# A change to a kernel

A Trainium2 kernel in Tile for eight cores. Each change is traced through the code before it is run; then its result is given, and at the end why.

## The inputs

From the reference program:

~~~python
kernel_name = 'mk_prb_d2_jaxref_r8_179cee'
~~~

The reference program's inputs, by name, type and shape, before any split over the cores:

~~~text
L0_attn_x: bfloat16 [4, 1024, 128]
L0_attn_w_kv_down: bfloat16 [128, 128]
L0_attn_w_kv_up: bfloat16 [128, 2048]
L0_attn_w_q: bfloat16 [128, 1024]
L0_attn_w_out: bfloat16 [1024, 128]
L0_ffn_w_gate: bfloat16 [352, 128]
L0_ffn_w_up: bfloat16 [352, 128]
L0_ffn_w_down: bfloat16 [128, 352]
L1_attn_wq: bfloat16 [128, 128]
L1_attn_bq: bfloat16 [128]
L1_attn_wk: bfloat16 [128, 128]
L1_attn_bk: bfloat16 [128]
L1_attn_wv: bfloat16 [128, 128]
L1_attn_bv: bfloat16 [128]
L1_attn_wo: bfloat16 [128, 128]
L1_attn_bo: bfloat16 [128]
L1_attn_rel_bias: bfloat16 [32, 16]
L1_ffn_W1: bfloat16 [512, 128]
L1_ffn_b1: bfloat16 [512]
L1_ffn_W2: bfloat16 [128, 512]
L1_ffn_b2: bfloat16 [128]
~~~

## The kernel

This version passes the check below.

~~~python
import numpy as np
from concourse import bass, mybir
from concourse.libnrt import (
    PhysicalAddress,
    get_dma_mask_from_physical,
    logical_to_physical_core_id,
    TRN2_NUM_CORES_PER_NODE as NODE,
)
AF = mybir.ActivationFunctionType
ALU = mybir.AluOpType
AX = mybir.AxisListType
F32, F16, BF, U32, I32 = (mybir.dt.float32, mybir.dt.float16, mybir.dt.bfloat16, mybir.dt.uint32, mybir.dt.int32)
GROUPS = [list(range(8))]
NEG = -1.0e30
S8 = float(np.sqrt(8.0))
EXPMASK = 0x7F800000
SHIFT = 25.0
RC_HI, RC_LO = 1e27, 1e-35
def input_shard_spec():
    b = ("core_a", "core_b")
    return {
        "L0_attn_x": (b, None, None),
        "L0_attn_w_q": (None, "hbm"),
        "L0_attn_w_out": ("hbm", None),
        "L0_ffn_w_gate": ("hbm", None),
        "L0_ffn_w_up": ("hbm", None),
        "L0_ffn_w_down": (None, "hbm"),
    }
def _phys(arm, rank):
    base = arm.logical - arm.logical % 8
    return logical_to_physical_core_id((base + rank) % NODE, arm.node_id_4, trn_type="TRN2")
def _route(arm, dst_rank):
    pd = _phys(arm, dst_rank)
    return dict(
        dma_engine_mask=get_dma_mask_from_physical(arm.pa.phys % NODE, pd),
        pid=PhysicalAddress.from_phys(pd).pnc,
        routing_id=arm.pa.rid,
    )
def _n_engines(arm, src, dst):
    return bin(get_dma_mask_from_physical(_phys(arm, src), _phys(arm, dst))).count("1")
def _buckets():
    r = np.arange(-127, 257)
    n = r
    nf = np.maximum(n, 1).astype(np.float32)
    large = 16 + (np.log(nf / np.float32(16)) / np.float32(np.log(8.0)) * np.float32(16)).astype(np.int32)
    large = np.minimum(large, 31)
    return np.maximum(np.where(n < 16, n, large), 0)
def kernel(tc, ins, outs):
    nc = tc.nc
    out = outs[0]
    mm = nc.tensor.matmul
    V, A, G = nc.vector, nc.scalar, nc.gpsimd
    import ml_dtypes
    eye = np.eye(128)
    kk, qq = np.meshgrid(np.arange(128), np.arange(128), indexing="ij")
    mT = np.where(kk > qq, NEG, 0.0)
    c_f32 = nc.inline_tensor(eye.astype(np.float32), name="c_eye32")
    c_f16 = nc.inline_tensor(eye.astype(np.float16), name="c_eye16")
    c_flip = nc.inline_tensor(eye[::-1].astype(np.float16), name="c_flip")
    c_bf = nc.inline_tensor(np.concatenate([eye, mT, mT.T], 1).astype(ml_dtypes.bfloat16), name="c_bf")
    sel = np.zeros((128, 8, 128))
    for p in range(2):
        for h in range(8):
            sel[64 * p + h, h, :] = 1.0
    c_sel = nc.inline_tensor(sel.astype(np.float16), name="c_sel")
    bk = _buckets()
    oh = (np.arange(32)[:, None] == bk[None, :]).astype(np.float32)
    oh[31, :] -= 1.0
    c_oh = nc.inline_tensor(oh.astype(ml_dtypes.bfloat16), name="c_oh")
    qL = np.zeros((5, 4, 4, 32))
    kL = np.zeros((5, 4, 4, 32))
    kL[0, :, :, 8] = 1.0
    for r in range(4):
        qL[1 + r, :, :, 9 + r] = S8
    qR = np.zeros((2, 5, 512))
    kR = np.zeros((5, 1024))
    qR[:, 0] = 1.0
    kR[0] = 1.0
    for r in range(3):
        qR[:, 1 + r, : 128 * (r + 1)] = 1.0
        kR[1 + r, 128 * (r + 1) : 128 * (r + 2)] = 1.0
    qR[0, 4] = 1.0
    kR[4, 512:] = 1.0
    c_qL = nc.inline_tensor(qL.reshape(5, 512).astype(np.float16), name="c_qL")
    c_kL = nc.inline_tensor(kL.reshape(5, 512).astype(np.float16), name="c_kL")
    c_qR = nc.inline_tensor(qR.reshape(10, 512).astype(np.float16), name="c_qR")
    c_kR = nc.inline_tensor(kR.astype(np.float16), name="c_kR")
    hf = np.zeros((2, 128, 1), np.float32)
    hf[1] = 1.0
    c_hf = nc.inline_tensor(hf.reshape(256, 1), name="c_hf")
    from contextlib import ExitStack
    with ExitStack() as es:
        cp = es.enter_context(tc.sbuf_pool(name="cp", bufs=1))
        wk2 = es.enter_context(tc.sbuf_pool(name="wk2", bufs=2))
        dr = es.enter_context(tc.tile_pool(name="dr", bufs=1, space=bass.MemoryType.DRAM))
        def T(shape, dt, name, tag=None):
            return cp.tile(shape, dt, name=name, tag=tag or name)
        pid_s = nc.sync.partition_id()
        h_s = pid_s % 2
        pid_v = nc.vector.partition_id()
        h_v = pid_v % 2
        xb = T([128, 8, 128], BF, "xb")
        xsrc = ins["L0_attn_x"][:, :, :].rearrange("b (t p) c -> p (b t) c", p=128)
        nc.sync.dma_start(out=xb[:, 0:4, :], in_=xsrc[:, 0:4, :])
        nc.scalar.dma_start(out=xb[:, 4:8, :], in_=xsrc[:, 4:8, :])
        id16 = T([128, 128], F16, "id16")
        nc.scalar.dma_start(out=id16[:], in_=c_f16[:, :])
        wkvd = T([128, 128], BF, "wkvd")
        nc.scalar.dma_start(out=wkvd[:], in_=ins["L0_attn_w_kv_down"][:, :])
        wq0 = T([128, 512], BF, "wq0")
        nc.scalar.dma_start(out=wq0[:], in_=ins["L0_attn_w_q"][:, :])
        wkv = T([128, 2, 512], BF, "wkv")
        wsrc = ins["L0_attn_w_kv_up"]
        nc.sync.dma_start(out=wkv[:, 0, :], in_=wsrc[:, bass.ds(h_s * 512, 512)])
        nc.sync.dma_start(out=wkv[:, 1, :], in_=wsrc[:, bass.ds(h_s * 512 + 1024, 512)])
        cbf = T([128, 3, 128], BF, "cbf")
        nc.sync.dma_start(out=cbf[:], in_=c_bf[:, :].rearrange("p (a b) -> p a b", a=3))
        idbf, mskT, mskN = cbf[:, 0, :], cbf[:, 1, :], cbf[:, 2, :]
        csel = T([128, 8, 128], F16, "csel")
        nc.sync.dma_start(out=csel[:], in_=c_sel[:, :, :])
        id32 = T([128, 128], F32, "id32")
        nc.sync.dma_start(out=id32[:], in_=c_f32[:, :])
        wgu = T([88, 4, 128], BF, "wgu")
        nc.sync.dma_start(out=wgu[:, 0:2, :], in_=ins["L0_ffn_w_gate"][:, :].rearrange("(a p) c -> p a c", p=88))
        nc.sync.dma_start(out=wgu[:, 2:4, :], in_=ins["L0_ffn_w_up"][:, :].rearrange("(a p) c -> p a c", p=88))
        wdn = T([128, 176], BF, "wdn")
        nc.sync.dma_start(out=wdn[:], in_=ins["L0_ffn_w_down"][:, :])
        wo0 = T([128, 4, 128], BF, "wo0")
        nc.sync.dma_start(out=wo0[:], in_=ins["L0_attn_w_out"][:, :].rearrange("(c p) n -> p c n", p=128))
        wl1raw = {}
        for nm in ("wq", "wk", "wv", "wo"):
            wl1raw[nm] = T([128, 128], BF, "l1" + nm)
            nc.sync.dma_start(out=wl1raw[nm][:], in_=ins["L1_attn_" + nm][:, :])
        rb = T([32, 16], BF, "rb")
        nc.sync.dma_start(out=rb[:], in_=ins["L1_attn_rel_bias"][:, :])
        coh = T([32, 384], BF, "coh")
        nc.sync.dma_start(out=coh[:], in_=c_oh[:, :])
        flip = T([128, 128], F16, "flip")
        nc.sync.dma_start(out=flip[:], in_=c_flip[:, :])
        hfl = T([128, 1], F32, "hfl")
        nc.sync.dma_start(out=hfl[:], in_=c_hf[bass.ds(h_s * 128, 128), :])
        qLt = T([5, 4, 4, 32], F16, "qLt")
        kLt = T([5, 4, 4, 32], F16, "kLt")
        qRt = T([5, 512], F16, "qRt")
        kRt = T([5, 1024], F16, "kRt")
        bqk = T([1, 2, 128], BF, "bqk")
        nc.sync.dma_start(out=qLt[:].rearrange("r a b c -> r (a b c)"), in_=c_qL[:, :])
        nc.sync.dma_start(out=kLt[:].rearrange("r a b c -> r (a b c)"), in_=c_kL[:, :])
        nc.sync.dma_start(out=qRt[:], in_=c_qR[bass.ds(h_s * 5, 5), :])
        nc.sync.dma_start(out=kRt[:], in_=c_kR[:, :])
        nc.sync.dma_start(out=bqk[:, 0, :], in_=ins["L1_attn_bq"][:].unsqueeze(0))
        nc.sync.dma_start(out=bqk[:, 1, :], in_=ins["L1_attn_bk"][:].unsqueeze(0))
        wt1 = T([128, 4, 128], BF, "w1w")
        nc.sync.dma_start(out=wt1[:], in_=ins["L1_ffn_W1"][:, :].rearrange("(c p) n -> p c n", p=128))
        wt2 = T([128, 4, 128], BF, "w2w")
        nc.sync.dma_start(out=wt2[:], in_=ins["L1_ffn_W2"][:, :].rearrange("p (c n) -> p c n", c=4))
        b1 = T([128, 4], BF, "b1")
        bvc = T([128, 1], BF, "bvc")
        bob2 = T([1, 2, 128], BF, "bob2")
        with nc.allow_non_contiguous_dma(reason="bias columns"):
            nc.sync.dma_start(out=b1[:], in_=ins["L1_ffn_b1"][:].rearrange("(c p) -> p c", p=128))
            nc.sync.dma_start(out=bvc[:], in_=ins["L1_attn_bv"][:].unsqueeze(1))
        nc.sync.dma_start(out=bob2[:, 0, :], in_=ins["L1_attn_bo"][:].unsqueeze(0))
        nc.sync.dma_start(out=bob2[:, 1, :], in_=ins["L1_ffn_b2"][:].unsqueeze(0))
        rx = T([128, 8, 128], F16, "rx")
        gat = T([128, 8, 4, 128], BF, "gat")
        G.memset(gat[:], 0.0)
        ones32 = T([128, 128], F32, "ones32")
        G.memset(ones32[:], 1.0)
        mneg = [T([128, 128], F16, f"mneg{i}") for i in range(2)]
        for i in range(2):
            G.memset(mneg[i][:], 0.0)
        v0 = T([128, 8, 8, 65], F16, "v0")
        G.memset(v0[:, :, :, 64:65], 1.0)
        def ln_stats(src, n, nm):
            st = T([128, n, 6], F32, nm + "st")
            mv = T([128, n, 2], F32, nm + "mv")
            for t in range(n):
                V.bn_stats(out=st[:, t, :], in_=src(t))
                V.bn_aggr(out=mv[:, t, :], in_=st[:, t, :])
            v = T([128, n], F32, nm + "v")
            V.tensor_scalar(out=v[:], in0=mv[:, :, 1], scalar1=1e-5, scalar2=None, op0=ALU.add)
            yi = T([128, n], I32, nm + "yi")
            V.tensor_scalar(out=yi[:], in0=v[:].bitcast(I32), scalar1=1, scalar2=None, op0=ALU.arith_shift_right)
            V.tensor_scalar(out=yi[:], in0=yi[:], scalar1=-1.0, scalar2=float(0x5F3759DF), op0=ALU.mult, op1=ALU.add)
            cur = yi[:].bitcast(F32)
            a = T([128, n], F32, nm + "a")
            for it in range(3):
                r = T([128, n], F32, f"{nm}r{it}")
                V.scalar_tensor_tensor(out=a[:], in0=cur, scalar=-0.5, in1=cur, op0=ALU.mult, op1=ALU.mult)
                V.tensor_tensor(out=a[:], in0=a[:], in1=v[:], op=ALU.mult)
                V.scalar_tensor_tensor(out=r[:], in0=a[:], scalar=1.5, in1=cur, op0=ALU.add, op1=ALU.mult)
                cur = r[:]
            return mv, r
        def quant(x3, P, nb, out3, nm):
            am = T([P, nb], F32, nm + "am")
            V.tensor_reduce(out=am[:], in_=x3, axis=AX.X, op=ALU.max, apply_absolute_value=True)
            sc = T([P, nb], F32, nm + "sc")
            V.tensor_scalar(out=sc[:], in0=am[:], scalar1=float(np.float32(1.0 / 6.0)), scalar2=1e-12, op0=ALU.mult, op1=ALU.max)
            rc = T([P, nb], F32, nm + "rc")
            V.tensor_scalar(out=rc[:], in0=sc[:], scalar1=1.0 + 2.0**-22, scalar2=None, op0=ALU.mult)
            V.reciprocal(rc[:], rc[:])
            y = wk2.tile([P, nb, 16], F32, tag="qy", name=nm + "y")
            bc = lambda ap: ap.unsqueeze(2).to_broadcast([P, nb, 16])
            G.tensor_tensor(out=y[:], in0=x3, in1=bc(rc[:]), op=ALU.mult)
            K = wk2.tile([P, nb, 16], F32, tag="qK", name=nm + "K")
            V.tensor_scalar(out=K[:].bitcast(U32), in0=y[:].bitcast(U32), scalar1=EXPMASK, scalar2=None, op0=ALU.bitwise_and)
            V.tensor_scalar(out=K[:], in0=K[:], scalar1=1.0, scalar2=1.5 * 2.0**22, op0=ALU.max, op1=ALU.mult)
            V.tensor_tensor(out=y[:], in0=y[:], in1=K[:], op=ALU.add)
            V.tensor_tensor(out=y[:], in0=y[:], in1=K[:], op=ALU.subtract)
            G.tensor_tensor(out=out3, in0=y[:], in1=bc(sc[:]), op=ALU.mult)
        blk = lambda i: slice(128 * i, 128 * i + 128)
        with tc.collective(replica_groups=GROUPS, shared_outs=[rx[:], gat[:]], sems=5) as cc:
            l0 = ExitStack()
            order = lambda: tc.manual_schedule(engines={mybir.EngineType.PE})
            ps0 = l0.enter_context(tc.psum_pool(name="ps0", bufs=2))
            pp0 = l0.enter_context(tc.sbuf_pool(name="pp0", bufs=5))
            def big(name):
                return ps0.tile([128, 1024], F32, tag="st", bufs=3, name=name)
            def small(name, dt=F32):
                return ps0.tile([128, 512 if dt == F32 else 1024], dt, tag="m", bufs=2, name=name)
            xn = T([128, 8, 128], F32, "xn", "x32")
            xn16 = T([128, 8, 128], F16, "xn16", "x16")
            xnT = T([128, 1024], F16, "xnT", "xT")
            latT = T([128, 1024], F16, "latT")
            qT = T([128, 4, 1024], F16, "qT", "qT")
            kT = T([128, 4, 1024], F16, "kT", "kT")
            oT = T([128, 8, 512], F16, "oT")
            tx = T([128, 8, 128], F16, "tx")
            xs = T([128, 8, 128], F32, "xs")
            rcs = T([128, 8, 8], F32, "rcs")
            stats = {}
            def ln0(n):
                stats[n] = mv, r = ln_stats(lambda t: xb[:, 4 * n + t, :], 4, f"ln0{n}")
                for t in range(4):
                    V.tensor_scalar(out=xn16[:, 4 * n + t, :], in0=xb[:, 4 * n + t, :], scalar1=mv[:, t, 0:1], scalar2=r[:, t : t + 1], op0=ALU.subtract, op1=ALU.mult)
                for t in range(4):
                    G.tensor_scalar(out=xn[:, 4 * n + t, :], in0=xb[:, 4 * n + t, :], scalar1=mv[:, t, 0:1], scalar2=r[:, t : t + 1], op0=ALU.subtract, op1=ALU.mult)
            def front_a(n):
                s = slice(512 * n, 512 * n + 512)
                pt = small("pxT", F16)
                for t in range(4):
                    nc.tensor.transpose(pt[:, blk(t)], xn16[:, 4 * n + t, :], id16[:])
                A.copy(out=xnT[:, s], in_=pt[:, 0:512])
                p = small("plat")
                mm(p[:], wkvd[:], xnT[:, s], start=True, stop=True)
                pq = []
                for c in (0, 2):
                    pq.append(big("pq"))
                    for d in range(2):
                        mm(pq[-1][:, 512 * d : 512 * d + 512], wq0[:, blk(c + d)], xnT[:, s], start=True, stop=True)
                V.tensor_copy(latT[:, s], p[:])
                for c in (0, 2):
                    A.mul(qT[:, c : c + 2, s], pq[c // 2][:].rearrange("p (c n) -> p c n", c=2), 0.125)
            def front_k(n):
                s = slice(512 * n, 512 * n + 512)
                for c in (0, 2):
                    p = big("pk")
                    for d in range(2):
                        mm(p[:, 512 * d : 512 * d + 512], wkv[:, 0, blk(c + d)], latT[:, s], start=True, stop=True)
                    (V.tensor_copy if c == 0 or n else A.copy)(out=kT[:, c : c + 2, s], in_=p[:].rearrange("p (c n) -> p c n", c=2))
            def front_v(n):
                for t in (4 * n, 4 * n + 2):
                    p = big("pv")
                    for d in range(2):
                        mm(p[:, 512 * d : 512 * d + 512], latT[:, blk(t + d)], wkv[:, 1, :], start=True, stop=True)
                    (V.tensor_copy if t % 4 else A.copy)(out=v0[:, t : t + 2, :, 0:64], in_=p[:].rearrange("p (t h d) -> p t h d", t=2, h=8))
            def rows(par):
                return slice(64 * par, 64 * par + 64)
            def normalise(j, po, par, hs):
                V.reciprocal(rcs[:, j, 4 * par : 4 * par + 4], po[:, :, 64])
                V.tensor_tensor(out=o16s[j][:].rearrange("p a b d -> p (a b) d")[:, hs, :], in0=po[:, :, 0:64], in1=rcs[:, j, 4 * par : 4 * par + 4].unsqueeze(2).to_broadcast([128, 4, 64]), op=ALU.mult)
            o16s = {}
            def true_tile(j):
                mt = true_max(j)
                true_exp(j, mt)
            def true_banks(j, par):
                hs = [2 * c + par for c in range(4)]
                off = [(h, i) for h in hs for i in range(j)]
                return [[(h, j) for h in hs]] + [off[4 * b : 4 * b + 4] for b in range(len(off) // 4)]
            def true_max(j):
                mp = wk2.tile([128, 8, 8], F32, tag="mp", name="mp")
                for b in range(j + 1):
                    for par in range(2):
                        bl = true_banks(j, par)[b]
                        tl = big("s")
                        if b == 0:
                            mm(tl[:, 0:512], idbf, mskN.unsqueeze(1).to_broadcast([128, 4, 128]), start=True, stop=False)
                        for n, (h, i) in enumerate(bl):
                            mm(tl[:, blk(n)], qT[rows(par), h // 2, blk(j)], kT[rows(par), h // 2, blk(i)], start=(b > 0 and n == 0), stop=(n == 3))
                        t3 = tl[:, 0:512].rearrange("p (n k) -> p n k", n=4)
                        if b == 0:
                            V.tensor_reduce(out=mp[:, par::2, j], in_=t3, axis=AX.X, op=ALU.max)
                        else:
                            for n, (h, i) in enumerate(bl):
                                V.tensor_reduce(out=mp[:, h, i : i + 1], in_=tl[:, blk(n)], axis=AX.X, op=ALU.max)
                mg = mneg[j % 2]
                V.tensor_reduce(out=mg[:, 0:8], in_=mp[:, :, 0 : j + 1], axis=AX.X, op=ALU.max, negate=True)
                V.tensor_copy(mg[:, 64:72], mg[:, 0:8])
                return mg
            def true_exp(j, mg):
                o16s[j] = wk2.tile([128, 2, 4, 64], F16, tag="o16", name="o16")
                p = small("pm", F16)
                nc.tensor.transpose(p[:, 0:128], mg[:], id16[:])
                mt = wk2.tile([128, 128], F16, tag="mt", name="mt")
                V.tensor_copy(mt[:], p[:, 0:128])
                for par in range(2):
                    po = small("po")
                    po3 = po[:, 0:260].rearrange("p (h d) -> p h d", h=4)
                    pus = {}
                    for b in range(j + 1):
                        bl = true_banks(j, par)[b]
                        tl = big("st")
                        if b == 0:
                            mm(tl[:, 0:512], idbf, mskT.unsqueeze(1).to_broadcast([128, 4, 128]), start=True, stop=False)
                        for n, (h, i) in enumerate(bl):
                            mm(tl[:, blk(n)], kT[rows(par), h // 2, blk(i)], qT[rows(par), h // 2, blk(j)], start=(b > 0 and n == 0), stop=False)
                        for n, (h, i) in enumerate(bl):
                            mm(tl[:, blk(n)], csel[rows(par), h, :], mt[rows(par), :], start=False, stop=(n == 3))
                        pu = wk2.tile([128, 512], BF, tag="put", bufs=8, name="put")
                        A.activation(pu[:], tl[:, 0:512], AF.Exp)
                        for n in range(4):
                            pus[bl[n]] = pu[:, blk(n)]
                    for c in range(4):
                        h = 2 * c + par
                        for i in range(j + 1):
                            mm(po3[:, c, :], pus[(h, i)], v0[:, i, h, :], start=(i == 0), stop=(i == j))
                    normalise(j, po3, par, slice(par, 8, 2))
                transpose_o(j)
                return mt
            def transpose_o(j):
                p = small("poT", F16)
                for c in range(4):
                    nc.tensor.transpose(p[:, blk(c)], o16s[j][:, c // 2, 2 * (c % 2) : 2 * (c % 2) + 2, :].rearrange("p a b -> p (a b)") , id16[:])
                V.tensor_copy(oT[:, j, :], p[:, 0:512])
            pend = []
            pos = {}
            def unit(j, c):
                w = 128 * (j + 1)
                tl = [big("st") for _ in range(2)]
                for i in range(j + 1):
                    for par in range(2):
                        mm(tl[par][:, blk(i)], kT[rows(par), c, blk(i)], qT[rows(par), c, blk(j)], start=(i % 4 == 0), stop=(i % 4 == 3 or i == j))
                pu = pp0.tile([128, 2, w], BF, tag="pu", name="pu")
                for par in range(2):
                    h = 2 * c + par
                    A.activation(pu[:, par, :], tl[par][:, 0:w], AF.Exp, bias=nb[:, h : h + 1])
                G.affine_select(out=pu[:, :, 128 * j : w], in_=pu[:, :, 128 * j : w], pattern=[[0, 2], [1, 128]], compare_op=ALU.is_ge, fill=0.0, base=0, channel_multiplier=-1)
                pend.append((j, c, pu))
            def drain(n=0):
                while len(pend) > n:
                    j, c, pu = pend.pop(0)
                    if c == 0:
                        o16s[j] = wk2.tile([128, 2, 4, 64], F16, tag="o16", name="o16")
                    if c % 2 == 0:
                        pos[j] = small("po")
                    po3 = pos[j][:, 0:260].rearrange("p (h d) -> p h d", h=4)
                    for par in range(2):
                        h = 2 * c + par
                        for i in range(j + 1):
                            mm(po3[:, 2 * (c % 2) + par, :], pu[:, par, blk(i)], v0[:, i, h, :], start=(i == 0), stop=(i == j))
                    if c % 2:
                        a = c // 2
                        normalise(j, po3, a, slice(4 * a, 4 * a + 4))
                    if c == 3:
                        late.append(j)
            late = []
            def attend(*todo):
                for j, c, *work in todo:
                    unit(j, c)
                    drain(1)
                    for w in work:
                        w()
                    if late and late[0] < j and c:
                        transpose_o(late.pop(0))
            def finish0(j):
                pf = small("pf")
                for c in range(4):
                    mm(pf[:, 0:128], oT[:, j, blk(c)], wo0[:, c, :], start=(c == 0), stop=False)
                for a in range(2):
                    mm(pf[:, 0:128], hqT[:, a, blk(j)], wdT[:, a, :], start=False, stop=(a == 1))
                V.tensor_copy(tx[:, j, :], pf[:, 0:128])
                G.tensor_tensor(out=xs[:, j, :], in0=xb[:, j, :], in1=tx[:, j, :], op=ALU.add)
            wguq = T([88, 4, 128], F32, "wguq")
            wguT = T([128, 352], F32, "wguT")
            wdq = T([128, 176], F16, "wdq")
            wdT = T([88, 2, 128], F16, "wdT")
            def ffn_wq():
                quant(wgu[:].rearrange("p a (n s) -> p (a n) s", s=16), 88, 32, wguq[:].rearrange("p a (n s) -> p (a n) s", s=16), "qwg")
                quant(wdn[:].rearrange("p (n s) -> p n s", s=16), 128, 11, wdq[:].rearrange("p (n s) -> p n s", s=16), "qwd")
            def ffn_wt():
                p = small("pwg")
                for a in range(4):
                    nc.tensor.transpose(p[:, 88 * a : 88 * a + 88], wguq[:, a, :], id32[0:88, 0:88])
                V.tensor_copy(wguT[:], p[:, 0:352])
                p = small("pwd", F16)
                for a in range(2):
                    nc.tensor.transpose(p[0:88, blk(a)], wdq[:, 88 * a : 88 * a + 88], id16[:])
                V.tensor_copy(wdT[:], p[0:88, 0:256].rearrange("p (a b) -> p a b", a=2))
            hqT = T([88, 2, 1024], F16, "hqT")
            fx = {}
            def ffn_x(n):
                xq = fx["xq", n] = wk2.tile([128, 4, 128], F32, tag="xq", bufs=1, name="xq")
                quant(xn[:, 4 * n : 4 * n + 4, :].rearrange("p a (n s) -> p (a n) s", s=16), 128, 32, xq[:].rearrange("p a (n s) -> p (a n) s", s=16), f"qx{n}")
            def ffn_xt(n):
                xqT = fx["xqT", n] = wk2.tile([128, 512], F32, tag="xqT", bufs=1, name="xqT")
                p = small("pxq")
                for t in range(4):
                    nc.tensor.transpose(p[:, blk(t)], fx["xq", n][:, t, :], id32[:])
                V.tensor_copy(xqT[:], p[:])
                fx["hid", n] = wk2.tile([128, 4, 176], F32, tag="hid", bufs=1, name="hid")
            def ffn_gu(n, t):
                xqT, hid = fx["xqT", n], fx["hid", n]
                p = big("pgu")
                p3 = p[:].rearrange("p (t n) -> p t n", t=2)
                for d in range(2):
                    mm(p3[:, d, 0:352], xqT[:, blk(t + d)], wguT[:], start=True, stop=True)
                th = wk2.tile([128, 2, 176], F32, tag="th", name="th")
                A.activation(th[:], p3[:, :, 0:176], AF.Tanh, scale=0.5)
                sg = wk2.tile([128, 2, 176], F32, tag="sg", name="sg")
                V.scalar_tensor_tensor(out=sg[:], in0=th[:], scalar=1.0, in1=p3[:, :, 0:176], op0=ALU.add, op1=ALU.mult)
                V.scalar_tensor_tensor(out=hid[:, t : t + 2, :], in0=sg[:], scalar=0.5, in1=p3[:, :, 176:352], op0=ALU.mult, op1=ALU.mult)
            def ffn_h(n):
                hq = fx["hq", n] = wk2.tile([128, 4, 176], F16, tag="hq", bufs=1, name="hq")
                quant(fx["hid", n][:].rearrange("p a (n s) -> p (a n) s", s=16), 128, 44, hq[:].rearrange("p a (n s) -> p (a n) s", s=16), f"qh{n}")
            def ffn_ht(n):
                for a in range(2):
                    p = small("phq", F16)
                    for t in range(4):
                        nc.tensor.transpose(p[0:88, blk(t)], fx["hq", n][:, t, 88 * a : 88 * a + 88], id16[:])
                    V.tensor_copy(hqT[:, a, 512 * n : 512 * n + 512], p[0:88, 0:512])
            wl1 = {}
            def l1_weights():
                for nm in ("wq", "wk", "wv", "wo"):
                    p = small("pw" + nm, BF)
                    nc.tensor.transpose(p[:, 0:128], wl1raw[nm][:], idbf)
                    if nm in ("wq", "wk"):
                        wt = T([128, 4, 4, 32], BF, "t" + nm)
                        G.memset(wt[:], 0.0)
                        V.tensor_copy(wt[:, :, :, 0:8], p[:, 0:128].rearrange("p (g i d) -> p g i d", g=4, i=4))
                    else:
                        wt = T([128, 128], BF, "t" + nm)
                        V.tensor_copy(wt[:], p[:, 0:128])
                    wl1[nm] = wt
            tab = T([128, 16, 2, 128], F16, "tab")
            tabx = T([128, 16, 128], F16, "tabx")
            def l1_tables():
                p = small("pvec")
                mm(p[0:16, 0:384], rb[:], coh[:], start=True, stop=True)
                vec = T([16, 384], F16, "vec")
                V.tensor_copy(vec[:], p[0:16, 0:384])
                vd = dr.tile([16, 384], F16, name="vd")
                nc.sync.dma_start(out=vd[:], in_=vec[:])
                with nc.allow_non_contiguous_dma(reason="Toeplitz"):
                    for b_, x0 in ((0, 0), (1, 128)):
                        src = bass.AP(tensor=vd[:].tensor, offset=vd[:].offset + x0, ap=[[1, 128], [384, 16], [1, 128]])
                        nc.sync.dma_start(out=tab[:, :, b_, :], in_=src)
                    for r in range(4):
                        nc.sync.dma_start(
                            out=kLt[1 + r : 2 + r, :, :, 9 + r : 10 + r].rearrange("r g i o -> r (g i) o"),
                            in_=vd[:, 0:1].unsqueeze(0),
                        )
                G.tensor_scalar(out=tabx[:], in0=tab[:, :, 1, :], scalar1=hfl[:, 0:1], scalar2=1.0, op0=ALU.mult, op1=ALU.mult)
                G.tensor_copy(qLt[0:1, :, :, 0:8], bqk[:, 0, :].rearrange("r (g i d) -> r g i d", g=4, i=4))
                G.tensor_copy(kLt[0:1, :, :, 0:8], bqk[:, 1, :].rearrange("r (g i d) -> r g i d", g=4, i=4))
            def ternary(w, nm):
                s1 = T([128, 1], F32, nm + "s1")
                V.tensor_reduce(out=s1[:], in_=w[:].rearrange("p a b -> p (a b)"), axis=AX.X, op=ALU.add, apply_absolute_value=True)
                p = small("pt" + nm)
                mm(p[:, 0:1], ones32[:], s1[:], start=True, stop=True)
                th = T([128, 2], F32, nm + "th")
                V.tensor_scalar(out=th[:, 0:1], in0=p[:, 0:1], scalar1=1.0 / 65536.0, scalar2=1e-8, op0=ALU.mult, op1=ALU.max)
                V.tensor_scalar(out=th[:, 0:1], in0=th[:, 0:1], scalar1=0.5, scalar2=None, op0=ALU.mult)
                V.tensor_scalar(out=th[:, 1:2], in0=th[:, 0:1], scalar1=-1.0, scalar2=None, op0=ALU.mult)
                a = T([128, 4, 128], BF, nm + "a")
                V.tensor_scalar(out=a[:], in0=w[:], scalar1=th[:, 0:1], scalar2=None, op0=ALU.is_gt)
                V.scalar_tensor_tensor(out=a[:], in0=w[:], scalar=th[:, 1:2], in1=a[:], op0=ALU.is_lt, op1=ALU.subtract)
                p = small("pu" + nm, BF)
                for c in range(4):
                    nc.tensor.transpose(p[:, blk(c)], a[:, c, :], idbf)
                wt = T([128, 4, 128], BF, nm + "t")
                V.tensor_scalar(out=wt[:].rearrange("p a b -> p (a b)"), in0=p[:, 0:512], scalar1=-1.0, scalar2=None, op0=ALU.mult)
                return wt
            wts = {}
            def l1_consts():
                b1f = wts["b1f"] = T([128, 4], F32, "b1f")
                G.tensor_copy(b1f[:], b1[:])
                p = small("pcr")
                mm(p[0:1, 0:128], bvc[:], wl1["wo"][:], start=True, stop=True)
                crow = wts["crow"] = T([1, 128], F32, "crow")
                V.tensor_tensor(out=crow[:], in0=p[0:1, 0:128], in1=bob2[:, 0, :], op=ALU.add)
                V.tensor_tensor(out=crow[:], in0=crow[:], in1=bob2[:, 1, :], op=ALU.add)
            nb = T([128, 8], F32, "nb")
            with order():
                ln0(0)
                front_a(0)
                front_k(0)
                mg0 = true_max(0)
                front_v(0)
                ln0(1)
                mt0 = true_exp(0, mg0)
                cmin = T([8, 1], F32, "cmin")
                V.tensor_reduce(out=cmin[:], in_=mt0[0:8, :], axis=AX.X, op=ALU.min)
                dg = T([8, 8], F32, "dg")
                V.tensor_scalar(out=dg[:], in0=id32[0:8, 0:8], scalar1=cmin[:, 0:1], scalar2=None, op0=ALU.mult)
                p = small("pcb")
                mm(p[:, 0:8], ones32[0:8, :], dg[:], start=True, stop=True)
                V.tensor_scalar(out=nb[:], in0=p[:, 0:8], scalar1=SHIFT, scalar2=None, op0=ALU.add)
                front_a(1)
                ffn_wq()
                ffn_x(0)
                attend((1, 0), (1, 1), (1, 2), (1, 3), (2, 0), (2, 1), (2, 2), (2, 3))
                front_k(1)
                attend((3, 0), (3, 1, ffn_wt), (3, 2, lambda: ffn_xt(0)), (3, 3))
                front_v(1)
                attend(
                    (4, 0, lambda: ffn_gu(0, 0)),
                    (4, 1, lambda: ffn_gu(0, 2)),
                    (4, 2, lambda: ffn_h(0), lambda: ffn_x(1)),
                    (4, 3, l1_weights),
                    (5, 0, l1_tables),
                    (5, 1),
                    (5, 2, lambda: ffn_ht(0)),
                    (5, 3, lambda: ffn_xt(1)),
                    (6, 0, lambda: ffn_gu(1, 0)),
                    (6, 1, lambda: ffn_gu(1, 2)),
                    (6, 2, lambda: ffn_h(1), lambda: finish0(0), lambda: finish0(1)),
                    (6, 3, lambda: finish0(2), lambda: finish0(3)),
                    (7, 0, lambda: wts.update(w1=ternary(wt1, "w1"))),
                    (7, 1, lambda: wts.update(w2=ternary(wt2, "w2"))),
                    (7, 2, l1_consts, lambda: ffn_ht(1)),
                    (7, 3, lambda: finish0(4), lambda: finish0(5)),
                )
                finish0(6)
                drain()
                transpose_o(7)
                finish0(7)
            w1t, w2t, b1f, crow = wts["w1"], wts["w2"], wts["b1f"], wts["crow"]
            ext = T([128, 2], F32, "ext")
            V.tensor_reduce(out=ext[:, 0:1], in_=rcs[:].rearrange("p a b -> p (a b)"), axis=AX.X, op=ALU.max)
            V.tensor_reduce(out=ext[:, 1:2], in_=rcs[:].rearrange("p a b -> p (a b)"), axis=AX.X, op=ALU.min)
            bad = T([128, 1], F32, "bad")
            V.tensor_scalar(out=bad[:], in0=ext[:, 0:1], scalar1=RC_HI, scalar2=None, op0=ALU.is_gt)
            V.scalar_tensor_tensor(out=bad[:], in0=ext[:, 1:2], scalar=RC_LO, in1=bad[:], op0=ALU.is_lt, op1=ALU.add)
            p = small("pbad")
            mm(p[0:1, 0:1], bad[:], ones32[:, 0:1], start=True, stop=True)
            nbad = T([1, 1], I32, "nbad")
            V.tensor_copy(nbad[:], p[0:1, 0:1])
            rv = nc.values_load(nbad[0:1, 0:1], min_val=0, max_val=256)
            with tc.If(rv > 0):
                for j in range(1, 8):
                    true_tile(j)
                    finish0(j)
            for arm in tc.SwitchCoreId([mybir.EngineType.Pool], n=4 * NODE):
                cc.remote_dma(rx[:], tx[:], remote_sem=cc.sems[0], **_route(arm, (arm.logical % 8) ^ 1))
            cc.wait_inc(cc.sems[0], 16, acquire=[rx[:]])
            l0.close()
            ps1 = es.enter_context(tc.psum_pool(name="ps1", bufs=1, reuse_waits="tile"))
            pp1 = es.enter_context(tc.sbuf_pool(name="pp1", bufs=8))
            def big1(name="d"):
                return ps1.tile([128, 1024], F32, tag="d", bufs=3, name=name)
            def misc(name, dt=F32):
                return ps1.tile([128, 512 if dt == F32 else 1024], dt, tag="m", bufs=1, name=name)
            x1 = T([128, 8, 128], F32, "x1", "x32")
            V.tensor_tensor(out=x1[:, 0:4, :], in0=xs[:, bass.ds(h_v * 4, 4), :], in1=rx[:, bass.ds(h_v * 4, 4), :], op=ALU.add)
            V.tensor_tensor(out=x1[:, 4:8, :], in0=xs[:, bass.ds(4 - h_v * 4, 4), :], in1=rx[:, bass.ds(4 - h_v * 4, 4), :], op=ALU.add)
            xm16 = T([128, 8, 128], F16, "xm16", "x16")
            xmT = T([128, 1024], F16, "xmT", "xT")
            q1 = T([128, 4, 512], F16, "q1")
            k1 = T([128, 4, 1024], F16, "k1", "kT")
            v1 = T([128, 8, 16, 32], F16, "v1", "qT")
            G.memset(v1[:], 0.0)
            G.memset(v1[:, :, :, 8:9], 1.0)
            g1 = T([128, 4, 512], BF, "g1")
            mpad = [T([128, 2, 4, 32], F16, f"mpad{i}") for i in range(2)]
            for i in range(2):
                G.memset(mpad[i][:], 0.0)
            qaug = {}
            def ln1(n):
                mv, r = ln_stats(lambda t: x1[:, 4 * n + t, :], 4, f"ln1{n}")
                for t in range(4):
                    V.tensor_scalar(out=xm16[:, 4 * n + t, :], in0=x1[:, 4 * n + t, :], scalar1=mv[:, t, 0:1], scalar2=r[:, t : t + 1], op0=ALU.subtract, op1=ALU.mult)
                pt = misc("pxmT", F16)
                for t in range(4):
                    nc.tensor.transpose(pt[:, blk(t)], xm16[:, 4 * n + t, :], id16[:])
                A.copy(out=xmT[:, 512 * n : 512 * n + 512], in_=pt[:, 0:512])
            def proj_q(g):
                p = misc("pq1")
                mm(p[:], wl1["wq"][:, g].rearrange("p a b -> p (a b)"), xmT[:, 0:512], start=True, stop=False)
                mm(p[:], qLt[:, g].rearrange("p a b -> p (a b)"), qRt[:], start=False, stop=True)
                A.mul(q1[:, g, :], p[:], 1.0 / S8)
            def proj_k(g):
                p = big1("pk1")
                for n in range(2):
                    s = slice(512 * n, 512 * n + 512)
                    mm(p[:, s], wl1["wk"][:, g].rearrange("p a b -> p (a b)"), xmT[:, s], start=True, stop=False)
                    mm(p[:, s], kLt[:, g].rearrange("p a b -> p (a b)"), kRt[:, s], start=False, stop=True)
                if g == 0:
                    A.copy(out=k1[:, g, 0:512], in_=p[:, 0:512])
                    V.tensor_copy(k1[:, g, 512:1024], p[:, 512:1024])
                else:
                    A.copy(out=k1[:, g, :], in_=p[:])
            def ffn1(c):
                p = big1("ph1")
                for d in range(2):
                    mm(p[:, 512 * d : 512 * d + 512], w1t[:, c + d, :], xmT[:, 0:512], start=True, stop=True)
                for d in range(2):
                    A.activation(g1[:, c + d, :], p[:, 512 * d : 512 * d + 512], AF.Gelu, bias=b1f[:, c + d : c + d + 1])
            def values1():
                p = big1("pv1")
                for t in range(8):
                    mm(p[:, blk(t)], xmT[:, blk(t)], wl1["wv"][:], start=(t % 4 == 0), stop=(t % 4 == 3))
                A.copy(out=v1[:, :, :, 0:8], in_=p[:].rearrange("p (t h d) -> p t h d", t=8, h=16))
            def rw(i):
                return slice(32 * i, 32 * i + 32)
            def sub(t, h):
                return tab[:, h, 1, :] if t else tabx[:, h, :]
            steps = [(tp, g) for tp in range(2) for g in range(4)]
            dlist = [(s_, tt, i0, n) for s_ in range(8) for tt in range(2) for i0 in (0, 2) for n in range(2)]
            alist = [(s_, kk, i0) for s_ in range(8) for kk in range(4) for i0 in (0, 2)]
            mps, pts, po1, o16s1 = {}, {}, {}, {}
            def maxes(d):
                s_, tt, i0, n = d
                tp, g = steps[s_]
                t = 2 * tp + tt
                if (tt, i0, n) == (0, 0, 0):
                    mps[s_] = wk2.tile([128, 2, 4, 2], F32, tag="mp1", name="mp1")
                tl = big1()
                bd = {t: "d", (t - 1) % 8: "s"}
                hit = [k for k in bd if k // 4 == n]
                def scores():
                    for u in range(2):
                        mm(tl[:, 512 * u : 512 * u + 512], q1[rw(i0 + u), g, blk(t)], k1[rw(i0 + u), g, 512 * n : 512 * n + 512], start=True, stop=(not hit))
                def band():
                    for u in range(2):
                        h = 4 * g + i0 + u
                        for m, k in enumerate(hit):
                            tb = tab[:, h, 0, :] if bd[k] == "d" else sub(t, h)
                            mm(tl[:, 512 * u + 128 * (k % 4) : 512 * u + 128 * (k % 4) + 128], tb, flip[:], start=False, stop=(m == len(hit) - 1))
                    V.tensor_reduce(out=mps[s_][:, tt, i0 : i0 + 2, n], in_=tl[:].rearrange("p (u k) -> p u k", u=2), axis=AX.X, op=ALU.max)
                return scores, band
            def augment(s_):
                tp, g = steps[s_]
                md = mpad[s_ % 2]
                V.tensor_reduce(out=md[:, :, :, 8], in_=mps.pop(s_)[:], axis=AX.X, op=ALU.max, negate=True)
                p = misc("pma")
                mm(p[:, 0:256], id16[:], q1[:, g, 256 * tp : 256 * tp + 256], start=True, stop=False)
                for tt in range(2):
                    mm(p[:, blk(tt)], md[:, tt].rearrange("p a b -> p (a b)"), id16[:], start=False, stop=(tt == 1))
                qa = qaug[s_] = wk2.tile([128, 256], F16, tag="qa", bufs=3, name="qa")
                A.copy(out=qa[:], in_=p[:, 0:256])
            def exps(a):
                s_, kk, i0 = a
                tp, g = steps[s_]
                t0 = 2 * tp
                qa = qaug[s_]
                tl = big1()
                todo = []
                for u in range(2):
                    h = 4 * g + i0 + u
                    for e in range(2):
                        k = 2 * kk + e
                        o = tl[:, 512 * u + 256 * e : 512 * u + 256 * e + 256]
                        if k == t0:
                            todo.append((u, o, flip[:], tab[:, h].rearrange("p a b -> p (a b)")))
                        elif k == t0 + 1:
                            todo.append((u, o[:, 128:256], flip[:], tab[:, h, 0, :]))
                        elif k == (t0 - 1) % 8:
                            todo.append((u, o[:, 0:128], flip[:], sub(t0, h)))
                def scores():
                    for e in range(2):
                        k = 2 * kk + e
                        for u in range(2):
                            mm(tl[:, 512 * u + 256 * e : 512 * u + 256 * e + 256], k1[rw(i0 + u), g, blk(k)], qa[rw(i0 + u), :], start=(e == 0), stop=(e == 1 and not todo))
                def band():
                    for n, (u, o, l, r_) in enumerate(todo):
                        mm(o, l, r_, start=False, stop=all(x[0] != u for x in todo[n + 1 :]))
                    pu = pp1.tile([128, 1024], BF, tag="pu1", name="pu1")
                    A.activation(pu[:], tl[:], AF.Exp)
                    for u in range(2):
                        for e in range(2):
                            pts[s_, i0 + u, 2 * kk + e] = pu[:, 512 * u + 256 * e : 512 * u + 256 * e + 256]
                return scores, band
            def values(s_, kk):
                g = steps[s_][1]
                if s_ % 2 == 0 and kk == 0:
                    po1[s_ // 2] = ps1.tile([128, 512], F32, tag="o", bufs=1, name="po1")
                o = po1[s_ // 2][:, 256 * (s_ % 2) : 256 * (s_ % 2) + 256]
                for e in range(2):
                    k = 2 * kk + e
                    for i in range(4):
                        mm(o[rw(i), :], v1[:, k, 4 * g + i, :], pts.pop((s_, i, k)), start=(k == 0), stop=(k == 7), tile_position=(0, 32 * i))
            oTs = {}
            def out_a(s_):
                o = po1[s_ // 2][:, 256 * (s_ % 2) : 256 * (s_ % 2) + 256]
                oTs[s_] = wk2.tile([128, 256], BF, tag="oTs", name="oTs")
                A.copy(out=oTs[s_][:], in_=o)
            def out_b(s_):
                tp, g = steps[s_]
                if g == 0:
                    o16s1[tp] = wk2.tile([128, 2, 16, 8], F16, tag="o161", name="o161")
                p = misc("poT1", BF)
                for tt in range(2):
                    nc.tensor.transpose(p[:, blk(tt)], oTs[s_][:, blk(tt)], idbf)
                p4 = p[:, 0:256].rearrange("p (t i d) -> p t i d", t=2, i=4)
                rc = wk2.tile([128, 2, 4], F32, tag="rc1", name="rc1")
                V.reciprocal(rc[:], p4[:, :, :, 8])
                V.tensor_tensor(out=o16s1[tp][:, :, 4 * g : 4 * g + 4, :], in0=p4[:, :, :, 0:8], in1=rc[:].unsqueeze(3).to_broadcast([128, 2, 4, 8]), op=ALU.mult)
            def fin1(tp):
                o16 = o16s1.pop(tp)
                p = misc("poT2", F16)
                for tt in range(2):
                    nc.tensor.transpose(p[:, blk(tt)], o16[:, tt].rearrange("p a b -> p (a b)"), id16[:])
                oT1 = wk2.tile([128, 256], F16, tag="oT1", name="oT1")
                A.copy(out=oT1[:], in_=p[:, 0:256])
                pf = misc("pf1")
                for tt in range(2):
                    t = 2 * tp + tt
                    o = pf[:, blk(tt)]
                    for c in range(4):
                        mm(o, g1[:, c, blk(t)], w2t[:, c, :], start=(c == 0), stop=False)
                    mm(o, ones32[0:1, :], crow[:], start=False, stop=False)
                    mm(o, oT1[:, blk(tt)], wl1["wo"][:], start=False, stop=True)
                y = T([128, 256], BF, f"y{tp}")
                V.tensor_tensor(out=y[:], in0=pf[:, 0:256], in1=x1[:, 2 * tp : 2 * tp + 2, :].rearrange("p a b -> p (a b)"), op=ALU.add)
                return y
            def send(tp, y):
                for arm in tc.SwitchCoreId([mybir.EngineType.Pool], n=4 * NODE):
                    rank = arm.logical % 8
                    cc.remote_dma(gat[:, rank, 2 * tp : 2 * tp + 2, :], y[:].rearrange("p (a b) -> p a b", a=2), remote_sem=cc.sems[1 + tp], **_route(arm, 0))
                    if rank == 0:
                        cc.wait_inc(cc.sems[1 + tp], sum(_n_engines(arm, r, 0) for r in range(8)), acquire=[gat[:]])
                for tt in range(2):
                    (nc.sync, nc.scalar)[tt].dma_start(
                        out=out[:, :, :].rearrange("b (h t p) c -> p (b h) t c", h=2, p=128)[:, :, 2 * tp + tt, :],
                        in_=gat[:, :, 2 * tp + tt, :],
                    )
            LEAD = 10
            with order():
                for n in range(2):
                    ln1(n)
                proj_q(0)
                proj_k(0)
                def lead(d):
                    for w in maxes(dlist[d]):
                        w()
                    if d % 8 == 7:
                        augment(d // 8)
                fill = [lambda: ffn1(0), lambda: ffn1(2), values1, lambda: proj_q(1), lambda: proj_k(1), lambda: proj_q(2), lambda: proj_k(2), lambda: proj_q(3), lambda: proj_k(3)]
                for d in range(LEAD):
                    lead(d)
                    if fill:
                        fill.pop(0)()
                ys = {}
                for n in range(len(alist) + 5):
                    if n < len(alist):
                        work = [exps(alist[n])]
                        d = n + LEAD
                        if d < len(dlist):
                            work.append(maxes(dlist[d]))
                        for sc, _ in work:
                            sc()
                        for _, bn in work:
                            bn()
                        if d < len(dlist) and d % 8 == 7:
                            augment(d // 8)
                    m = n - 2
                    if m >= 0 and m < len(alist) and m % 2 == 1:
                        values(alist[m][0], alist[m][1])
                        if m % 8 == 7:
                            out_a(m // 8)
                    m = n - 4
                    if m >= 0 and m % 8 == 7 and m < len(alist):
                        out_b(m // 8)
                        if steps[m // 8][1] == 3:
                            ys[steps[m // 8][0]] = fin1(steps[m // 8][0])
            for tp in range(2):
                send(tp, ys[tp])
~~~

## The check

Each version is built for the chip and then run in the instruction-level simulator with its race detector on. The run must end, and the outputs must be finite and agree with the reference within bounds. A version can fail by a data race, a semaphore race, a deadlock, NaN or inf, wrong values, a read of memory that it has not written, or a refusal by the build. The simulator fills memory that was never written with NaN and refuses most reads of bytes that still belong to an earlier tile. Tile gives a tile its slot at its first write; tiles of one tag take their slots in the order in which the code first writes them, while other ready work may be reordered; a deadlock over slots is found when the kernel is built. The race detector takes semaphore waits and drains, with what follows from them, as order. Queue order serves between TensorE's matmuls and transposes, except in the row-tile case below; on another engine it does not order a compute instruction's write after an earlier compute instruction's read, whatever the distance. It also counts as data races, when nothing orders them, two engines on one PSUM bank and 32-partition quadrant, reads included; two matmuls from different row tiles of one tiling mode into one bank and quadrant; and two Pool instructions in which different Q7 cores both read or both write the same 16 partitions, the cores being counted from each operand's start partition. A wait on an engine's compute instruction covers its earlier compute instructions. Most reads of SBUF or PSUM bytes last written under another tensor's name are refused, padding included.

## Change 1, to the kernel above

~~~diff
--- before.py
+++ after.py
@@ -164,7 +164,7 @@
         nc.sync.dma_start(out=bob2[:, 1, :], in_=ins["L1_ffn_b2"][:].unsqueeze(0))
         rx = T([128, 8, 128], F16, "rx")
         gat = T([128, 8, 4, 128], BF, "gat")
-        G.memset(gat[:], 0.0)
+        V.memset(gat[:], 0.0)
         ones32 = T([128, 128], F32, "ones32")
         G.memset(ones32[:], 1.0)
         mneg = [T([128, 128], F16, f"mneg{i}") for i in range(2)]
@@ -172,6 +172,12 @@
             G.memset(mneg[i][:], 0.0)
         v0 = T([128, 8, 8, 65], F16, "v0")
         G.memset(v0[:, :, :, 64:65], 1.0)
+        v1 = T([128, 8, 16, 32], F16, "v1")
+        V.memset(v1[:], 0.0)
+        G.memset(v1[:, :, :, 8:9], 1.0)
+        mpad = [T([128, 2, 4, 32], F16, f"mpad{i}") for i in range(2)]
+        for i in range(2):
+            G.memset(mpad[i][:], 0.0)
         def ln_stats(src, n, nm):
             st = T([128, n, 6], F32, nm + "st")
             mv = T([128, n, 2], F32, nm + "mv")
@@ -185,7 +191,7 @@
             V.tensor_scalar(out=yi[:], in0=yi[:], scalar1=-1.0, scalar2=float(0x5F3759DF), op0=ALU.mult, op1=ALU.add)
             cur = yi[:].bitcast(F32)
             a = T([128, n], F32, nm + "a")
-            for it in range(3):
+            for it in range(2):
                 r = T([128, n], F32, f"{nm}r{it}")
                 V.scalar_tensor_tensor(out=a[:], in0=cur, scalar=-0.5, in1=cur, op0=ALU.mult, op1=ALU.mult)
                 V.tensor_tensor(out=a[:], in0=a[:], in1=v[:], op=ALU.mult)
@@ -210,6 +216,9 @@
             V.tensor_tensor(out=y[:], in0=y[:], in1=K[:], op=ALU.subtract)
             G.tensor_tensor(out=out3, in0=y[:], in1=bc(sc[:]), op=ALU.mult)
         blk = lambda i: slice(128 * i, 128 * i + 128)
+        def warm(o):
+            n = o.shape[-1]
+            mm(o, wq0[:, 0:128], wq0[:, 0:n], start=True, stop=True)
         with tc.collective(replica_groups=GROUPS, shared_outs=[rx[:], gat[:]], sems=5) as cc:
             l0 = ExitStack()
             order = lambda: tc.manual_schedule(engines={mybir.EngineType.PE})
@@ -272,7 +281,11 @@
                 V.tensor_tensor(out=o16s[j][:].rearrange("p a b d -> p (a b) d")[:, hs, :], in0=po[:, :, 0:64], in1=rcs[:, j, 4 * par : 4 * par + 4].unsqueeze(2).to_broadcast([128, 4, 64]), op=ALU.mult)
             o16s = {}
             def true_tile(j):
-                mt = true_max(j)
+                mg = true_max(j)
+                p = small("pm", F16)
+                nc.tensor.transpose(p[:, 0:128], mg[:], id16[:])
+                mt = wk2.tile([128, 128], F16, tag="mt", name="mt")
+                V.tensor_copy(mt[:], p[:, 0:128])
                 true_exp(j, mt)
             def true_banks(j, par):
                 hs = [2 * c + par for c in range(4)]
@@ -298,12 +311,8 @@
                 V.tensor_reduce(out=mg[:, 0:8], in_=mp[:, :, 0 : j + 1], axis=AX.X, op=ALU.max, negate=True)
                 V.tensor_copy(mg[:, 64:72], mg[:, 0:8])
                 return mg
-            def true_exp(j, mg):
+            def true_exp(j, mt):
                 o16s[j] = wk2.tile([128, 2, 4, 64], F16, tag="o16", name="o16")
-                p = small("pm", F16)
-                nc.tensor.transpose(p[:, 0:128], mg[:], id16[:])
-                mt = wk2.tile([128, 128], F16, tag="mt", name="mt")
-                V.tensor_copy(mt[:], p[:, 0:128])
                 for par in range(2):
                     po = small("po")
                     po3 = po[:, 0:260].rearrange("p (h d) -> p h d", h=4)
@@ -327,7 +336,6 @@
                             mm(po3[:, c, :], pus[(h, i)], v0[:, i, h, :], start=(i == 0), stop=(i == j))
                     normalise(j, po3, par, slice(par, 8, 2))
                 transpose_o(j)
-                return mt
             def transpose_o(j):
                 p = small("poT", F16)
                 for c in range(4):
@@ -338,6 +346,7 @@
             def unit(j, c):
                 w = 128 * (j + 1)
                 tl = [big("st") for _ in range(2)]
+                warm(tl[0][:, 0:512])
                 for i in range(j + 1):
                     for par in range(2):
                         mm(tl[par][:, blk(i)], kT[rows(par), c, blk(i)], qT[rows(par), c, blk(j)], start=(i % 4 == 0), stop=(i % 4 == 3 or i == j))
@@ -491,25 +500,31 @@
                 V.tensor_tensor(out=crow[:], in0=p[0:1, 0:128], in1=bob2[:, 0, :], op=ALU.add)
                 V.tensor_tensor(out=crow[:], in0=crow[:], in1=bob2[:, 1, :], op=ALU.add)
             nb = T([128, 8], F32, "nb")
-            with order():
+            with tc.manual_schedule(engines={mybir.EngineType.PE, mybir.EngineType.DVE, mybir.EngineType.Activation}):
                 ln0(0)
                 front_a(0)
+                ln0(1)
                 front_k(0)
                 mg0 = true_max(0)
-                front_v(0)
-                ln0(1)
-                mt0 = true_exp(0, mg0)
+                p = small("pm", F16)
+                nc.tensor.transpose(p[:, 0:128], mg0[:], id16[:])
+                mt0 = wk2.tile([128, 128], F16, tag="mt", name="mt")
+                V.tensor_copy(mt0[:], p[:, 0:128])
                 cmin = T([8, 1], F32, "cmin")
                 V.tensor_reduce(out=cmin[:], in_=mt0[0:8, :], axis=AX.X, op=ALU.min)
                 dg = T([8, 8], F32, "dg")
                 V.tensor_scalar(out=dg[:], in0=id32[0:8, 0:8], scalar1=cmin[:, 0:1], scalar2=None, op0=ALU.mult)
+                front_v(0)
                 p = small("pcb")
                 mm(p[:, 0:8], ones32[0:8, :], dg[:], start=True, stop=True)
                 V.tensor_scalar(out=nb[:], in0=p[:, 0:8], scalar1=SHIFT, scalar2=None, op0=ALU.add)
+                true_exp(0, mt0)
+            with order():
+                attend((1, 0), (1, 1))
                 front_a(1)
                 ffn_wq()
                 ffn_x(0)
-                attend((1, 0), (1, 1), (1, 2), (1, 3), (2, 0), (2, 1), (2, 2), (2, 3))
+                attend((1, 2), (1, 3), (2, 0), (2, 1), (2, 2), (2, 3))
                 front_k(1)
                 attend((3, 0), (3, 1, ffn_wt), (3, 2, lambda: ffn_xt(0)), (3, 3))
                 front_v(1)
@@ -568,13 +583,7 @@
             xmT = T([128, 1024], F16, "xmT", "xT")
             q1 = T([128, 4, 512], F16, "q1")
             k1 = T([128, 4, 1024], F16, "k1", "kT")
-            v1 = T([128, 8, 16, 32], F16, "v1", "qT")
-            G.memset(v1[:], 0.0)
-            G.memset(v1[:, :, :, 8:9], 1.0)
             g1 = T([128, 4, 512], BF, "g1")
-            mpad = [T([128, 2, 4, 32], F16, f"mpad{i}") for i in range(2)]
-            for i in range(2):
-                G.memset(mpad[i][:], 0.0)
             qaug = {}
             def ln1(n):
                 mv, r = ln_stats(lambda t: x1[:, 4 * n + t, :], 4, f"ln1{n}")
@@ -668,6 +677,7 @@
                         elif k == (t0 - 1) % 8:
                             todo.append((u, o[:, 0:128], flip[:], sub(t0, h)))
                 def scores():
+                    warm(tl[:, 0:384])
                     for e in range(2):
                         k = 2 * kk + e
                         for u in range(2):
@@ -737,6 +747,9 @@
                     )
             LEAD = 10
             with order():
+                w = big1("warm")
+                for n in range(20):
+                    warm(w[:, 0:512])
                 for n in range(2):
                     ln1(n)
                 proj_q(0)
~~~

### Trace

1. The diff, hunk by hunk.
   - `gat` memset moves from Pool to VectorE.
   - `v1` (own tag now, not "qT") and `mpad` are allocated and memset before the collective; the later copies are deleted.
   - The Newton loop in `ln_stats` goes from 3 trips to 2.
   - `warm(o)` is added: a matmul of `wq0` against itself into `o`.
   - `true_exp` takes `mt`; the transpose of `mg` and the copy to `mt` move to its callers.
   - `unit` warms `tl[0][:, 0:512]`.
   - The head of layer 0 is reordered under `manual_schedule` for PE, DVE and Activation; `attend` is split around `front_a(1)`.
   - `exps.scores` warms `tl[:, 0:384]`; 20 warms go into a `big1("warm")` tile before `ln1`.

2. `V.memset(gat[:], 0.0)`: could a peer's `remote_dma` into rank 0's `gat` land before the zeros? `gat` is in `shared_outs=[rx[:], gat[:]]`, and the memset is still traced before `tc.collective(...)` opens. Tile follows accesses by tile, not by engine, and it gives collectives ready signals that peers wait for. A VectorE memset is therefore a tracked predecessor as the Pool one was. BF in SBUF is a legal target. The question closes on the position of the line.

3. `v1`: `V.memset(v1[:], 0.0)` covers 8*16*32 elements, then `G.memset(v1[:, :, :, 8:9], 1.0)` overwrites one column. These are on two engines over one tile, a WAW that Tile tracks with a semaphore. Later `A.copy(out=v1[:, :, :, 0:8], ...)` fills columns 0 to 7, and 9 to 31 keep zeros under the name `v1`. `values` reads `v1[:, k, 4 * g + i, :]`, all 32 columns written. No phase-1 tile writes the tag "v1", so nothing clobbers it. `mpad` is the same: all zeros, then column 8 by `augment`. Each `mpad[i]` has its own tag, so its early allocation meets no other tile.

4. Space: `v1` adds 8192 bytes a partition, since `qT` keeps its own 8192. Constants and inputs through `mpad` sum to about 50,500 bytes. The tiles from `x32` to `rcs` add 41,216, giving 91,700. FFN weights and `hqT` add 8,416, giving 100,200. Layer 1 tables, ternary tiles and weights add about 20,200; `q1`, `g1` and `y` add 9,200; statistics and quant columns under 4,500, giving about 134,000. `wk2` is about 41,300: `qy` and `qK` 11,264, `put` 8192, the rest smaller. `pp0` is 5*4096 = 20,480. The total is about 196,000. The Trainium skill puts usable SBUF at about 208 KiB, 212,992 bytes, so some 17,000 remain. `pp1` opens after `l0.close()` and needs 16,384, less than `pp0`.

5. Newton trips: the seed `0x5F3759DF` is off by up to 3.4 percent; one trip leaves about 1.8e-3, the second about 5e-6. Can 5e-6 hurt? `xn16` and `xm16` are fp16, whose rounding is about 5e-4. The fp4-like `quant` of `xn` scales by the block maximum of the same token, so a common factor on a row cancels in `y` apart from rounding. `hid` may move by 1e-5 and flip a few near-tie elements of 180,000, each a single small term of a 176-term sum. The output is bf16. No visible bound is threatened.

6. `warm` in `unit`: operands `wq0[:, 0:128]` and `wq0[:, 0:512]` are bf16, K=128, output 128x512 fp32, exactly bank 0 of `tl[0]`. `wq0` is loaded by DMA and never rewritten. Does its content leak into scores? For j=1, i=0 has start=True: bits of that bank clear and columns 0:128 are overwritten. For i=1 start is False with bits clear: columns 128:256 are overwritten. For j=4, i=4 starts again in bank 1, which warm never touched. For j=7, i=0 to 3 fill bank 0 and i=4 to 7 bank 1. The exponent reads only `0:w`, all rewritten. The Trainium skill says a matmul with `first_mm` clears the whole bank's bits, which closes this.

7. Row tiles: warm uses all 128 rows, then `rows(0)` writes the same bank. That is a change of tiling mode, not two row tiles of one mode, and par 1 goes to `tl[1]`. So queue order serves.

8. `warm(tl[:, 0:384])` in `exps`: `n` is 384, bank 0 only. Next, e=0,u=0 has start=True over columns 0:256; e=0,u=1 starts bank 1; e=1,u=0 writes 256:512 with bits cleared, so it overwrites columns 256:384 of warm. Band matmuls then add. Row tile i0 alone uses bank 0. First trip (0,0,0) and last (7,3,2) have the same shape.

9. The 20-warm tile: `big1("warm")` is tag "d", bufs 3, first written before any `pk1`. It has writers only, all TensorE, so its release follows the twentieth. Under `order()`, `pk1` and the lead tiles are first written after that. `ps1` uses 3*2+1+1 = 8 banks, reused from `ps0` after its tiles' releases. The name `w` at kernel level is shadowed locally in `lead`, `attend`, `unit` and `ternary`.

10. The three-engine block: can a fixed order cycle over slots? Serial walk: `front_a(0)` takes small `pt`, `plat` and two big `pq`, all evacuated within it. `front_k` uses two big tiles, each copied out at once. `true_max(0)` uses two big "s" tiles, reduced at once. "pm" is copied to `mt0`; `front_v` and "pcb" follow, each with its reader next. `true_exp(0)` uses one "po" and one "st" per `par`, `put` 1 of 8, `o16` 1 of 2. No tile waits for a later reader while its slot is demanded, so program order on every engine is a finished run. Pool's `xn` writes gate nothing in the block.

11. Data order there: `cmin` reads `mt0` after its copy; `nb` follows `pcb`; `true_exp(0, mt0)` reads `mt0` before any second "mt". `ln0(1)` precedes `front_a(1)`. `attend((1, 0), (1, 1))` needs `kT`, `qT` and `v0` for blocks 0 and 1 only, from `front_*(0)`, and `nb`, which is set. Units up to j=3 use `qT` columns below 512, and `front_k(1)` and `front_v(1)` still precede j=4. The conditional path `true_tile` builds `mt` itself and passes it.

12. Weighing: no step reached a fault. The riskiest new access is the junk written by `warm` into score banks; `start=(i % 4 == 0)` and `start=(e == 0)` close it. The remaining doubt is the builder's handling of a three-engine manual schedule and the looser rsqrt. The forecast is a pass.

Verdict before the run: it passes the check (chance of passing: 83 in 100).

### Result

The version passed the check.

## Why change 1 passed

A near version read memory that it had not written, or went out of bounds:

~~~text
concourse.bass_interp.WorkerFailure: Worker process crashed during simulation: 3 (exit code 1), 4 (exit code 1), 5 (exit code 1), 6 (exit code 1), 7 (exit code 1), 8 (exit code 1)
Worker 3 raised RuntimeError: Attempt to read data for sbuf tensor gat_170 (id: 36) accessed memory that's uninitialized
(The other workers' errors are in this exception's `raised`, and on stderr.)
~~~

From that version to this one:

~~~diff
--- before.py
+++ after.py
@@ -165,4 +165,5 @@
         rx = T([128, 8, 128], F16, "rx")
         gat = T([128, 8, 4, 128], BF, "gat")
+        V.memset(gat[:], 0.0)
         ones32 = T([128, 128], F32, "ones32")
         G.memset(ones32[:], 1.0)
@@ -173,5 +174,5 @@
         G.memset(v0[:, :, :, 64:65], 1.0)
         v1 = T([128, 8, 16, 32], F16, "v1")
-        G.memset(v1[:], 0.0)
+        V.memset(v1[:], 0.0)
         G.memset(v1[:, :, :, 8:9], 1.0)
         mpad = [T([128, 2, 4, 32], F16, f"mpad{i}") for i in range(2)]
~~~

The near version broke at `gat`. In `send` every rank pushes `gat[:, rank, ...]` to rank 0 through `_route(arm, 0)`, so only rank 0's `gat` is filled: eight ranks by two `tp` slices. The code after the arms is not conditional. Every core runs the two `dma_start` calls with `in_=gat[:, :, 2 * tp + tt, :]`. On the other ranks nothing but the memset ever writes those bytes.

`V.memset(gat[:], 0.0)` keeps that read legal. Which engine does it makes no difference to this rule. The near version has no memset of `gat`, and its run stops with "sbuf tensor gat_170 ... accessed memory that's uninitialized". The message names the tensor but not the reader; the output DMAs are the only local reads of `gat` in the code. The other line that differs only moves the memset of `v1` from Pool to VectorE and does not touch `gat`. The rule comes from the check: unwritten memory is NaN and most reads of it are refused, this one included.

On rank 0 the zeros must come before the peers' data. The memset is traced before `tc.collective(..., shared_outs=[rx[:], gat[:]], sems=5)` opens, and the output DMAs there wait through `acquire=[gat[:]]`. The passing run raised no race on it.

The `warm` writes are also safe: `start=(i % 4 == 0)` and `start=(e == 0)` clear the bank's bits, and the real matmuls then overwrite what is read.

On a chip. No chip run of this version is shown, and a pass in the simulator leaves that open.

The trace in hindsight. The forecast was right. Step 2 treated the `gat` memset only as a question of order against the peers' writes. It never asked who else writes `gat` on ranks 1 to 7, which is what the near version's failure shows, so the pass was reached without that reason. Steps 3, 6 and 8 closed the `v1` and `warm` risks.

Step 8 is false in "First trip (0,0,0) and last (7,3,2) have the same shape". In the first, k = 0 and 1 equal t0 and t0+1, giving four band matmuls; in the last t0 = 2 and k = 6 and 7, giving none. The finding there still holds, since the score matmuls that clear the bits and overwrite columns 0:512 are the same in both trips.

The result settles both doubts of step 12 for this check: the three-engine manual schedule built, and two Newton trips stayed within bounds.

To carry over. When the memset of a buffer filled by remote pushes is moved or dropped, check each rank that reads the buffer without receiving any push, as well as the order of the memset against the pushes.
